# A change to a kernel

A Trainium2 kernel in raw Bass. Each change is traced through the code before it is run; then its result is given, and at the end why.

## The inputs

From the reference program:

~~~python
kernel_name = 'mk_prb_d2_jaxref_r8_28e499'
~~~

The reference program's inputs, by name, type and shape:

~~~text
L0_attn_x: float32 [32, 256, 128]
L0_attn_rms_w: float32 [128]
L0_attn_in_proj: float32 [128, 512]
L0_attn_conv_w: float32 [256, 4]
L0_attn_conv_b: float32 [256]
L0_attn_x_proj: float32 [256, 40]
L0_attn_dt_w: float32 [8, 256]
L0_attn_dt_b: float32 [256]
L0_attn_A_log: float32 [256, 16]
L0_attn_D: float32 [256]
L0_attn_out_proj: float32 [256, 128]
L0_ffn_Wr: float32 [128, 8]
L0_ffn_br: float32 [8]
L0_ffn_W1: float32 [8, 128, 512]
L0_ffn_b1: float32 [8, 512]
L0_ffn_W2: float32 [8, 512, 128]
L0_ffn_b2: float32 [8, 128]
L1_attn_Wq_down: float32 [128, 1024]
L1_attn_Wk_down: float32 [128, 1024]
L1_attn_Wv_down: float32 [128, 1024]
L1_attn_Wq_up_c: float32 [64, 4]
L1_attn_Wq_up_e: float32 [64, 4]
L1_attn_Wk_up_c: float32 [64, 4]
L1_attn_Wk_up_e: float32 [64, 4]
L1_attn_Wv_up: float32 [64, 8]
L1_attn_Wc: float32 [128, 128]
L1_ffn_wg: float32 [128, 128]
L1_ffn_we: float32 [128, 128, 128]
~~~

## The kernel

This version passes the check below. Parts that the changes do not touch are left out, as marked.

~~~python
from contextlib import ExitStack
import numpy as np
import concourse.bass as bass
from concourse import mybir
F32 = mybir.dt.float32
BF16 = mybir.dt.bfloat16
ALU = mybir.AluOpType
ACT = mybir.ActivationFunctionType
AX = mybir.AxisListType
P = 128
NTOK = 32 * 256
NT = NTOK // P
D = 128
L = 256
EPS = 1e-5
T0 = 512
J0 = T0 // P
IT0 = NTOK // T0
HALF = 2
S = 16
RANK = 8
E0 = 8
FB = 4
TOP_P = 0.8
B_AT, DT_AT = 64, 96
class Signal:
    def __init__(self, sem, per):
        self.sem, self.per = sem, per
    def at(self, c, k):
        return c * self.per + (2 * self.per + k)
def layer0(nc, ctx, t, dram, b_d):
    def sb(name, shape, dt=F32):
        return ctx.enter_context(nc.sbuf_tensor(name, shape, dt))
    def signal(name, per):
        return Signal(ctx.enter_context(nc.semaphore(name)), per)
    def sem(name):
        return ctx.enter_context(nc.semaphore(name))
    XC, XT = 6, (NT - J0) // 6
# ... lines 39 to 43 left out
    A = sb("A", [P, HALF, S]); Dp = sb("Dp", [P, HALF]); outproj = sb("outproj", [P, HALF, D])
# ... lines 45 to 49 left out
    XN = sb("XN", [P, J0, D]); XR = sb("XR", [P, J0, D]); xrT = sb("xrT", [P, T0])
# ... lines 51 to 63 left out
    dA = ctx.enter_context(nc.psum_tensor("dA", [P, HALF, T0], F32))
    UP = [ctx.enter_context(nc.psum_tensor(f"UP{i}", [P, 512], F32)) for i in range(2)]
    DN = ctx.enter_context(nc.psum_tensor("DN", [P, 512], F32))
    Cp = [ctx.enter_context(nc.psum_tensor(f"Cp{i}", [P, 512], F32)) for i in range(2)]
    FRO = ctx.enter_context(nc.psum_tensor("FRO", [P, 512], F32))
    front = signal("front", 11)
# ... lines 70 to 81 left out
    xn_ready = signal("xn_ready", 4); dbx_ready = signal("dbx_ready", S); y_init = signal("y_init", 1)
# ... lines 83 to 114 left out
    WD, WDT = flat[:, 0:3 * HEADS * LAT].rearrange("p (n c) -> p n c", n=3), flat[:, 3 * HEADS * LAT:4 * HEADS * LAT]
    BD = H[:].rearrange("p a b c -> p (a b c)")[:, 0:3 * 4 * DH].rearrange("p (n r h d) -> p n r h d", n=3, r=2, h=2)
# ... lines 117 to 126 left out
    FIRST, OTHERS = slice(0, J0), slice(J0, NT)
    STATS_END = 2 * XC
    PROJ0 = 8
    def pipeline(fore, start, slot, end, eng, between=lambda s: None, finish=None):
        def stage_and_slot(s, it, par, first=False):
            if finish is None:
                slot(s, it, par, first=first)
                fore(s, it + 1, 1 - par)
            else:
                fore(s, it + 1, 1 - par)
                slot(s, it, par, first=first)
                finish(s, it, False)
# ... lines 139 to 155 left out
    def _(sp):
# ... lines 157 to 172 left out
        def load_b(k, it, par):
            src = b_d[par if k < S // 2 else 1 - par]
            if k == S // 2:
                sp.wait_ge(b_stored.sem, b_stored.at(it + 1, 16))
                sp.sem_inc(sp_paced, 1)
            sp.wait_ge(dbx_ready.sem, dbx_ready.at(it, 2 * k - 2))
            pair = 2 * k % S
            sp.dma_start(Bs[:, k % 2], src[pair:pair + 2, :].unsqueeze(0).to_broadcast([P, 2, T0])).then_inc(b_loaded[k % 2].sem, 16)
        def slot(s, it, par, first=False, final=False):
            if s % 2 == 1 and not (final and s + 3 >= S):
                load_b((s + 3) // 2, it, par)
        def fore(s, n, q):
            if s == 9:
                sp.wait_ge(dt_copied.sem, dt_copied.at(n, 1))
                sp.dma_start(b_d[q], dtB[B_AT:B_AT + S, :]).then_inc(b_stored.sem, 16)
        def start():
            load_b(S // 2, -1, 1)
            load_b(S // 2 + 1, -1, 1)
        pipeline(fore, start, slot, lambda it, par: None, sp)
    LOADED = 16 * len(loads)
    @block.tensor
    def _(pe):
# ... lines 195 to 212 left out
        def up(e, it, par, blocks):
            q = par if e < E0 else 1 - par
            if e == E0 and blocks[0] == 0:
                pe.wait_ge(xT_copied.sem, xT_copied.at(it + 1, 1))
            for f in blocks:
                k = e * FB + f
                pe.wait_ge(relu_done.sem, relu_done.at(it, k - 1))
                nc.tensor.matmul(UP[k % 2][:], W1[:, e % E0, f * P:(f + 1) * P], xnT[:, q, :], start=True, stop=True).then_inc(upf.sem, 1)
        def down(e, it, tiles):
            if tiles[0] == 0:
                pe.wait_ge(relu_done.sem, relu_done.at(it, (e + 1) * FB))
                pe.wait_ge(acc_done.sem, acc_done.at(it, e))
            for j in tiles:
                for f in range(FB):
                    last = nc.tensor.matmul(DN[:, j * P:(j + 1) * P], hT[:, e % 2, f, j * P:(j + 1) * P], W2[:, e, f, :],
                                            start=(f == 0), stop=(f == FB - 1))
            if tiles[-1] == J0 - 1:
                last.then_inc(downf.sem, 1)
        def output(it, par, tiles, last_one=False):
            if tiles[0] == 0:
                if not last_one:
                    pe.wait_ge(gT_copied.sem, gT_copied.at(it + 1, 1))
                pe.wait_ge(yz_done.sem, yz_done.at(it, 1))
            for j in tiles:
                nc.tensor.matmul(FRO[:, j * P:(j + 1) * P], gT[:, par, :], b2[:, j, :], start=True, stop=False)
                for h in range(HALF):
                    last = nc.tensor.matmul(FRO[:, j * P:(j + 1) * P], y[:, par, h, j * P:(j + 1) * P], outproj[:, h, :],
                                            start=False, stop=(h == 1))
            if tiles[-1] == J0 - 1:
                last.then_inc(outf.sem, 1)
        def make_c(s, it, par):
            q = par if s < S else 1 - par
            if s == S:
                pe.wait_ge(cc_done.sem, cc_done.at(it + 1, 1))
            pe.wait_ge(prod_done.sem, prod_done.at(it, s - 1))
            nc.tensor.matmul(Cp[s % 2][:], sel[:, s % S, :], CC[:, q, :], start=True, stop=True).then_inc(cready.sem, 1)
        def start():
            pe.wait_ge(wloaded, 16 * (len(wloads) + J0))
            up(E0, -1, 1, range(FB))
            make_c(S, -1, 1)
        def slot(s, it, par, first=False, final=False):
            more_up = not (final and s == S - 2)
            if s % 2 == 1:
# ... lines 256 to 266 left out
        def fore(s, n, q):
            if s == 2:
                pe.wait_ge(xn_ready.sem, xn_ready.at(n, 2))
                pe.wait_ge(gT_copied.sem, gT_copied.at(n - 1, 1))
                pe.wait_ge(x_done.sem, x_done.at(n - 2, 1))
# ... lines 272 to 274 left out
            elif s == 3:
                pe.wait_ge(xn_ready.sem, xn_ready.at(n, 3))
                pe.wait_ge(xT_copied.sem, xT_copied.at(n, 1))
                for j in range(J0):
# ... lines 279 to 313 left out
        def between(s):
            if PROJ0 <= s < PROJ0 + 6:
                project((s - PROJ0) // 2, (s - PROJ0) % 2)
        pipeline(fore, start, slot, lambda it, par: output(it, par, range(J0), last_one=True), pe, between)
    @block.scalar
    def _(act):
# ... lines 320 to 323 left out
        def roots(tiles, stat_step, root_done):
            act.wait_ge(stat_step, 7)
            nc.scalar.activation(stats[:, tiles, 0], q1[:, tiles], ACT.Sqrt).then_inc(root_done, 1)
            act.wait_ge(stat_step, 15)
            nc.scalar.activation(stats[:, tiles, 0], q2[:, tiles], ACT.Sqrt).then_inc(root_done, 1)
        roots(FIRST, stat_step, root_done)
        act.wait_ge(prep, 1)
        def project(n, part):
            if part == 0:
                act.wait_ge(wT, n + 1)
                nc.scalar.copy(WDT, dA[:].rearrange("p h t -> p (h t)")).then_inc(wTc, 1)
                return
            act.wait_ge(wE, n + 1)
            e = Cp[0][:, 0:256].rearrange("p (b r d) -> p b r d", r=2, d=2 * DH)
            if n == 2:
                nc.scalar.copy(wvg[:, 0:P].rearrange("p (b d) -> p b d", b=8), e[:, :, 0, :]).then_inc(wTc, 1)
            else:
                nc.scalar.copy(t["wq" if n == 0 else "wk"][:].rearrange("p (b d) -> p b d", b=8), e[:, :, 0, :])
                nc.scalar.copy(t["wqr" if n == 0 else "wkr"][:].rearrange("p (b d) -> p b d", b=8), e[:, :, 1, :]).then_inc(wTc, 1)
        def between(s):
            if PROJ0 <= s < PROJ0 + 6:
                project((s - PROJ0) // 2, (s - PROJ0) % 2)
            if s == STATS_END:
                roots(OTHERS, stat_step2, root_done2)
        def make_da(s, it, par):
            q = par if s < S else 1 - par
            if s == S:
                act.wait_ge(delta_done.sem, delta_done.at(it + 1, 1))
            act.wait_ge(scan_done.sem, scan_done.at(it, s))
            for h in range(HALF):
                nc.scalar.activation(dA[:, h, :].rearrange("p (b l) -> p b l", l=L)[:, :, 1:L],
                                     delta[:, q, h, :].rearrange("p (b l) -> p b l", l=L)[:, :, 1:L],
                                     ACT.Exp, scale=A[:, h, s % S:s % S + 1]).then_inc(da_ready.sem, 1)
        def relus(e, it, blocks):
            for f in blocks:
                k = e * FB + f
                act.wait_ge(upf.sem, upf.at(it, k + 1))
                if f == 0:
                    act.wait_ge(downf.sem, downf.at(it, e - 1))
                nc.scalar.activation(hT[:, e % 2, f, :], UP[k % 2][:], ACT.Relu, bias=b1[:, e % E0, f:f + 1]).then_inc(relu_done.sem, 1)
        def start():
            relus(E0, -1, range(FB))
            act.wait_ge(blanked, 1)
            make_da(S, -1, 1)
        def slot(s, it, par, first=False, final=False):
            if s % 2 == 0 and not (final and s == S - 2):
                relus(s // 2 + 1, it, range(0, 2))
            if not (final and s + 1 >= S):
                make_da(s + 1, it, par)
        def finish(s, it, final):
            if s % 2 == 0 and not (final and s == S - 2):
                relus(s // 2 + 1, it, range(2, FB))
        def delta_input(h, n):
            if h == 0:
                act.wait_ge(xi_done.sem, xi_done.at(n, 1))
            act.wait_ge(front.sem, front.at(n, 9 + h))
            nc.scalar.activation(umax[:, h, :], FRO[:], ACT.Relu, bias=dtb[:, h:h + 1])
            nc.scalar.activation(soft[:, h, :], FRO[:], ACT.Abs, bias=dtb[:, h:h + 1]).then_inc(u_done.sem, 1)
# ... lines 382 to 429 left out
    def _(pool):
# ... lines 431 to 437 left out
        def make_dbx(s, it, par):
            q = par if s < S else 1 - par
            if s == S:
                pool.wait_ge(dx_done.sem, dx_done.at(it + 1, 1))
            k = s // 2
            pool.wait_ge(b_loaded[k % 2].sem, b_loaded[k % 2].at(it, 16 * (k // 2 + 1)))
            pool.wait_ge(scan_done.sem, scan_done.at(it, s - 1))
            nc.gpsimd.tensor_tensor(dBx[:, s % 2], dx[:, q], Bs[:, k % 2, s % 2, :].unsqueeze(1).to_broadcast([P, HALF, T0]),
                                    ALU.mult).then_inc(dbx_ready.sem, 1)
        def slot(s, it, par, first=False, final=False):
            if not (final and s + 1 >= S):
                make_dbx(s + 1, it, par)
        def fore(s, n, q):
            def wide(v):
                return v[:, bass.ds(n * J0, J0)].unsqueeze(2).to_broadcast([P, J0, D])
            xs = X[:, bass.ds(n * J0, J0), :]
            if s == 0:
# ... lines 455 to 457 left out
                pool.sem_inc(paced, 1)
                nc.gpsimd.tensor_tensor(XR[:], xs, wide(mean), ALU.subtract).then_inc(xn_ready.sem, 1)
                pool.wait_ge(xn_ready.sem, xn_ready.at(n, 1))
                nc.gpsimd.tensor_tensor(XN[:], XR[:], wide(rstd), ALU.mult).then_inc(xn_ready.sem, 1)
            elif s == 1:
                pool.wait_ge(xn_ready.sem, xn_ready.at(n, 2))
                nc.gpsimd.tensor_tensor(XR[:], XN[:], wide(rrms), ALU.mult).then_inc(xn_ready.sem, 1)
            elif s == 2:
                pool.wait_ge(x_done.sem, x_done.at(n - 2, 1))
                pool.sem_inc(paced, 1)
                nc.gpsimd.tensor_tensor(FF[:, q], XN[:], xs, ALU.add).then_inc(xn_ready.sem, 1)
            elif s == 11:
                other = pr[:].unsqueeze(2).to_broadcast([P, J0, E0, E0])
# ... lines 471 to 490 left out
    def _(dve):
# ... lines 492 to 494 left out
        def norms(tiles, stat_step, root_done):
            token_stats(nc, dve, tiles, stats, mean, rstd, q1, q2, stat_step, root_done)
            r, b = rstd[:, tiles], q2[:, tiles]
            dve.wait_ge(stat_step, 12)
            nc.vector.tensor_tensor(b, b, r, ALU.mult).then_inc(stat_step, 1)
            dve.wait_ge(stat_step, 13)
            nc.vector.tensor_tensor(b, b, r, ALU.mult).then_inc(stat_step, 1)
            dve.wait_ge(stat_step, 14)
            nc.vector.tensor_scalar(b, b, EPS, None, ALU.add).then_inc(stat_step, 1)
            inverse_root(nc, dve, rrms[:, tiles], b, stats[:, tiles, 0], stat_step, root_done, 15, 2)
# ... lines 505 to 530 left out
        def add(s, it, par):
            if s == 0:
                dve.wait_ge(y_init.sem, y_init.at(it, 1))
            dve.wait_ge(prod_done.sem, prod_done.at(it, s + 1))
            dve.wait_ge(add_done.sem, add_done.at(it, s))
            nc.vector.tensor_tensor(y[:, par], y[:, par], H[:, s % 2], ALU.add).then_inc(add_done.sem, 1)
        def close(it, par):
            add(S - 1, it, par)
            dve.wait_ge(add_done.sem, add_done.at(it, S))
            nc.vector.tensor_tensor(y[:, par], y[:, par], zs[:, par], ALU.mult).then_inc(yz_done.sem, 1)
        def store(it, par):
            dve.wait_ge(outf.sem, outf.at(it, 1))
            dve.wait_ge(acc_done.sem, acc_done.at(it, E0))
            nc.vector.tensor_tensor(X[:, bass.ds(it * J0, J0), :], FRO[:].rearrange("p (j d) -> p j d", d=D), FF[:, par],
                                    ALU.add).then_inc(x_done.sem, 1)
        def restatistic(it):
            dve.wait_ge(x_done.sem, x_done.at(it, 1))
            for j in range(J0):
                last = nc.vector.bn_stats(stats[:, bass.ds(it * J0 + j, 1), :].rearrange("p o s -> p (o s)"),
                                          X[:, bass.ds(it * J0 + j, 1), :].rearrange("p o d -> p (o d)"))
            last.then_inc(restat.sem, 1)
        def accumulate(e, it, par):
            dve.wait_ge(downf.sem, downf.at(it, e + 1))
            dve.wait_ge(acc_done.sem, acc_done.at(it, e))
            if e == 0:
                dve.wait_ge(xn_ready.sem, xn_ready.at(it, 4))
            for j in range(J0):
                last = nc.vector.scalar_tensor_tensor(FF[:, par, j, :], DN[:, j * P:(j + 1) * P], gate[:, par, j, e:e + 1],
                                                      FF[:, par, j, :], ALU.mult, ALU.add)
            last.then_inc(acc_done.sem, 1)
        def slot(s, it, par, first=False, final=False):
            dve.wait_ge(da_ready.sem, da_ready.at(it, 2 * s + 2))
            dve.wait_ge(dbx_ready.sem, dbx_ready.at(it, s + 1))
# ... lines 564 to 580 left out
        def end(it, par):
            accumulate(E0 - 1, it, par)
            close(it, par)
            store(it, par)
            restatistic(it)
        def seqs(ap):
            return ap.rearrange("p (b l) -> p b l", l=L)
        def over(v, n=E0):
            return v.unsqueeze(2).to_broadcast([P, J0, n])
        def fore(s, n, q):
            def gstep(ins, k):
                ins.then_inc(gate_step.sem, 1)
                dve.wait_ge(gate_step.sem, gate_step.at(n, k))
# ... lines 594 to 619 left out
            elif s == 10:
                dve.wait_ge(hi_done.sem, hi_done.at(n, 1))
                nc.vector.scalar_tensor_tensor(rest[:], hi[:], split[0:3 * S, 0:1], FRO[0:3 * S, :], ALU.mult, ALU.add).then_inc(rest_done.sem, 1)
            elif s == 11:
                dve.wait_ge(mid_done.sem, mid_done.at(n, 1))
                dve.wait_ge(cready.sem, cready.at(n - 2, S))
                nc.vector.scalar_tensor_tensor(CC[:, q, :], mid[:], split[0:3 * S, 1:2], rest[:], ALU.mult, ALU.add).then_inc(cc_done.sem, 1)
                dve.wait_ge(gexp.sem, gexp.at(n, 1))
                gstep(nc.vector.tensor_reduce(g4[:, 1, :], pe_[:], AX.X, ALU.add), 4)
# ... lines 629 to 652 left out
NSEQ = NTOK // L
HEADS, LAT, DH = 16, 64, 8
GROUPS = 4
HG = HEADS // GROUPS
TERMS = ((0, 0), (0, 1), (0, 2), (1, 0), (1, 1), (2, 0))
KQ = len(TERMS) * DH
SCALE = 1.0 / float(np.sqrt(DH))
E1, CAP = 128, 32
NSLOT = E1 * CAP
# ... lines 662 to 678 left out
def inverse_root(nc, dve, out, v, root, stat_step, root_done, k, r):
    dve.wait_ge(root_done, r)
    nc.vector.reciprocal(out, root).then_inc(stat_step, 1)
    dve.wait_ge(stat_step, k + 1)
    nc.vector.tensor_tensor(root, out, out, ALU.mult).then_inc(stat_step, 1)
    dve.wait_ge(stat_step, k + 2)
    nc.vector.tensor_tensor(root, root, v, ALU.mult).then_inc(stat_step, 1)
    dve.wait_ge(stat_step, k + 3)
    nc.vector.tensor_scalar(root, root, -0.5, 1.5, ALU.mult, ALU.add).then_inc(stat_step, 1)
    dve.wait_ge(stat_step, k + 4)
    nc.vector.tensor_tensor(out, out, root, ALU.mult).then_inc(stat_step, 1)
def layer1(nc, ctx, t, dram, scratch):
    def sb(name, shape, dt=F32):
        return ctx.enter_context(nc.sbuf_tensor(name, shape, dt))
    def signal(name, per):
        return Signal(ctx.enter_context(nc.semaphore(name)), per)
    def sem(name):
        return ctx.enter_context(nc.semaphore(name))
# ... lines 697 to 705 left out
    XN = sb("XN2", [P, 2, J1, D]); XM = sb("XM2", [P, J1, D]); xnT = sb("xnT2", [P, L])
    t1 = sb("t1", [P, 2, L]); t2 = sb("t2", [P, 2, L]); QK = sb("QK", [P, 2, L]); R1 = sb("R1", [P, 2, L])
    SPL = sb("SPL", [P, 3, 2, L], BF16)
    QS = [sb(f"QS{i}", [64, HEADS, L], BF16) for i in range(2)]
    KS = [sb(f"KS{i}", [64, HEADS, L], BF16) for i in range(2)]
    V = [sb(f"V{i}", [P, J1, HEADS, DH + 1]) for i in range(2)]; VN = sb("VN", [P, 2, J1, HEADS, DH])
    PT = sb("PT", [P, 2, 1536])
    OSB = sb("OSB", [P, GROUPS, L]); rec = sb("rec", [P, HEADS]); YN = sb("YN", [P, J1, HEADS, DH]); yT = sb("yT", [P, L])
    NM = sb("NM", [P, J1, HEADS]); NR = sb("NR", [P, J1, HEADS]); NMS = sb("NMS", [P, J1, P // HEADS, HEADS], BF16)
    NMT = sb("NMT", [3 * HEADS, L], BF16)
    mx = sb("mx", [P, J1, 8]); ix = sb("ix", [P, J1, 8], mybir.dt.uint32); ef = sb("ef", [P, J1, 2])
    MK = sb("MK", [P, J1, 2, P], BF16); cs = sb("cs", [P, 2, P]); loc = sb("loc", [P, J1, 2])
    zeros = sb("zeros", [P, 2 * NTOK * D // (P * NSEQ)])
    SS = [ctx.enter_context(nc.psum_tensor(f"SS{i}", [P, 1536], F32)) for i in range(2)]
    FR = ctx.enter_context(nc.psum_tensor("FR", [P, 512], F32))
    OT = ctx.enter_context(nc.psum_tensor("OT", [P, 2, L], F32))
    FRb = FR[:].bitcast(BF16)
    fr_x = signal("fr_x", 1); fr_vg = signal("fr_vg", 1); fr_qk = signal("fr_qk", 1); fr_rot = signal("fr_rot", 1)
    fr_route = signal("fr_route", 2); fr_nm = signal("fr_nm", 1); fr_o = signal("fr_o", 2); fr_y = signal("fr_y", 1)
    fr_wc = signal("fr_wc", 1); p1 = signal("p1", GROUPS); p2 = signal("p2", GROUPS); pv = signal("pv", GROUPS)
    xT_done = signal("xT_done", 1); v_done = signal("v_done", 1); part_done = signal("part_done", 2)
    nm_copied = signal("nm_copied", 1); exp_done = signal("exp_done", GROUPS); ot_copied = signal("ot_copied", 2)
    yT_done = signal("yT_done", 1)
    top = signal("top", 4); rope = signal("rope", 2); route = signal("route", 13); max_done = signal("max_done", 8)
    nm_step = signal("nm_step", 4); epi = signal("epi", 4); x_upd = signal("x_upd", 1)
    xn_ready = signal("xn_ready1", 2); rest = signal("rest1", 3); v_placed = signal("v_placed", 1)
    xn_stored = signal("xn_stored", 16); parts_out = signal("parts_out", 16); parts_in = [signal(f"parts_in{i}", 16 * 12) for i in range(2)]
    nm_out = signal("nm_out", 16); nm_in = signal("nm_in", 16)
    loaded = sem("loaded1"); stat_step = sem("stat_step1"); root_done = sem("root_done1"); we_loaded = sem("we_loaded")
# ... lines 735 to 741 left out
    LOADED = 16 * len(loads)
    parts_d, nm_d, xn_d, y_d = scratch["parts"], scratch["nm"], scratch["xn"], scratch["y"]
    def schedule(eng, norm=None, front=None, split=None, pass1=None, maxima=None, pass2=None, values=None, epilogue=None):
        def do(piece, *args):
            if piece is not None:
                piece(*args)
        def step(c, par, normed=True, fronted=True, passed1=True, passed2=True, closed=True):
            other = 1 - par
            for g in range(GROUPS):
                if passed1:
                    do(pass1, g, c + 1, other)
                if g == 0:
                    if fronted:
                        do(front, 0, c + 2, par)
                    if closed:
                        do(values, GROUPS - 1, c - 1, other)
                    if fronted:
                        do(front, 1, c + 2, par)
                if g == 1 and fronted:
                    do(front, 3, c + 2, par)
                if g == 2 and closed:
                    do(epilogue, 2, c - 1, other)
                if g == 3 and fronted:
                    do(front, 5, c + 2, par)
                if passed2:
                    do(pass2, g, c, par)
                if g == 0 and fronted:
                    do(front, 2, c + 2, par)
                if g == 1 and fronted:
                    do(split, 0, c + 2, par)
                if g == 1 and closed:
                    do(epilogue, 0, c - 1, other)
                if g == 2:
                    if closed:
                        do(epilogue, 3, c - 1, other)
                    if normed:
                        do(norm, c + 3, other)
                if g == 3 and passed1:
                    do(maxima, c + 1, other)
                if passed2 and g:
                    do(values, g - 1, c, par)
                if g == 1:
                    if closed:
                        do(epilogue, 1, c - 1, other)
                    if fronted:
                        do(split, 1, c + 2, par)
                if g == 2 and fronted:
                    do(front, 4, c + 2, par)
        do(norm, 0, 0)
        step(-2, 0, passed1=False, passed2=False, closed=False)
        step(-1, 1, passed2=False, closed=False)
        step(0, 0, closed=False)
        with eng.Fori(0, NSEQ // 2 - 2) as i:
            for k in range(2):
                step(i * 2 + (1 + k), 1 - k)
        step(NSEQ - 3, 1, normed=False)
        step(NSEQ - 2, 0, normed=False, fronted=False)
        step(NSEQ - 1, 1, normed=False, fronted=False, passed1=False)
        step(NSEQ, 0, normed=False, fronted=False, passed1=False, passed2=False)
    @block.sync
    def _(sp):
        for dst, src in loads:
            sp.dma_start(dst, src, allow_slow_non_contiguous=True).then_inc(loaded, 16)
        sp.wait_ge(poolset, 2)
        sp.wait_ge(stat_step, 1)
        sp.sem_inc(xn_stored.sem, 32)
        sp.sem_inc(parts_out.sem, 32)
        for half in range(2):
            sp.sem_inc(parts_in[half].sem, 2 * 16 * 12)
        sp.sem_inc(nm_out.sem, 32)
        sp.sem_inc(nm_in.sem, 32)
        def norm(c, par):
            sp.wait_ge(xn_ready.sem, xn_ready.at(c, 2))
            sp.dma_start(xn_d.rearrange("(i p) d -> p i d", p=P)[:, bass.ds(c * J1, J1), :], XN[:, par]).then_inc(xn_stored.sem, 16)
            sp.dma_start(WE[:, bass.ds(c * (E1 // NSEQ), E1 // NSEQ), :],
                         dram["L1_ffn_we"].rearrange("e d f -> d e f")[:, bass.ds(c * (E1 // NSEQ), E1 // NSEQ), :]).then_inc(we_loaded, 16)
            sp.dma_start(y_d.rearrange("(p c r) d -> p c (r d)", p=P, c=NSEQ)[:, bass.ds(c, 1), :],
                         zeros[:].unsqueeze(1)).then_inc(yzero, 16)
        def load(half, c, par):
            sp.wait_ge(p2.sem, p2.at(c - 2, 2 * half + 2))
            heads = slice(half * HEADS // 2, (half + 1) * HEADS // 2)
            src = parts_d[par].rearrange("(h d) (r q t) -> d r q h t", d=DH, r=3, q=2)
            for n, term in enumerate(TERMS):
                for q, dst in enumerate((QS, KS)):
                    sp.dma_start(dst[par][DH * n:DH * n + DH, heads, :], src[:, term[q], q, heads, :]).then_inc(parts_in[half].sem, 16)
        def split(k, c, par):
            if k == 1:
                sp.wait_ge(rest.sem, rest.at(c, 3))
                for half in range(2):
                    sp.wait_ge(parts_in[half].sem, parts_in[half].at(c - 2, 16 * 12))
                sp.dma_start(parts_d[par], SPL[:].rearrange("p r q t -> p (r q t)")).then_inc(parts_out.sem, 16)
        def front(k, c, par):
            if k == 4:
                sp.wait_ge(parts_out.sem, parts_out.at(c, 16))
                load(0, c, par)
        def maxima(c, par):
            sp.wait_ge(nm_copied.sem, nm_copied.at(c, 1))
            sp.wait_ge(nm_in.sem, nm_in.at(c - 1, 16))
            sp.dma_start(nm_d[par], NMT[:]).then_inc(nm_out.sem, 16)
            sp.wait_ge(nm_out.sem, nm_out.at(c, 16))
            sp.dma_start(QS[par][KQ:KQ + 3, :, :], nm_d[par].rearrange("(r h) t -> r h t", r=3)).then_inc(nm_in.sem, 16)
        def pass1(g, c, par):
            if g == 0:
                load(1, c, par)
        schedule(sp, norm=norm, front=front, split=split, pass1=pass1, maxima=maxima)
        sp.wait_ge(xn_stored.sem, xn_stored.at(NSEQ - 1, 16))
        sp.wait_ge(nm_in.sem, nm_in.at(NSEQ - 1, 16))
        sp.wait_ge(we_loaded, 16 * NSEQ)
        sp.wait_ge(yzero, 16 * NSEQ)
    @block.tensor
    def _(pe):
        for s in (fr_x, fr_vg, fr_qk, fr_rot, fr_route, fr_nm, fr_o, fr_y, fr_wc, p1, p2, pv):
            pe.sem_inc(s.sem, 2 * s.per)
        pe.wait_ge(loaded, LOADED)
        pe.wait_ge(poolset, 2)
        pe.wait_ge(stat_step, 1)
        def front(k, c, par):
            if k == 0:
                pe.wait_ge(nm_copied.sem, nm_copied.at(c - 2, 1))
                pe.wait_ge(route.sem, route.at(c - 1, 10))
                pe.wait_ge(xn_ready.sem, xn_ready.at(c, 2))
                for j in range(J1):
                    last = nc.tensor.transpose(FR[:, j * P:(j + 1) * P], XN[:, par, j, :], ident[:])
                last.then_inc(fr_x.sem, 1)
            elif k == 1:
                pe.wait_ge(xT_done.sem, xT_done.at(c, 1))
                for j in range(J1):
                    last = nc.tensor.matmul(FR[:, 2 * j * P:2 * (j + 1) * P], xnT[:, j * P:(j + 1) * P], wvg[:], start=True, stop=True)
                last.then_inc(fr_vg.sem, 1)
            elif k == 2:
                pe.wait_ge(v_done.sem, v_done.at(c, 1))
                pe.wait_ge(top.sem, top.at(c, 4))
                for q, w in enumerate((wq, wk)):
                    last = nc.tensor.matmul(FR[:, q * L:(q + 1) * L], w[:], xnT[:], start=True, stop=True)
                last.then_inc(fr_qk.sem, 1)
            elif k == 3:
                pe.wait_ge(rope.sem, rope.at(c, 1))
                for q, w in enumerate((wqr, wkr)):
                    last = nc.tensor.matmul(FR[:, q * L:(q + 1) * L], w[:], xnT[:], start=True, stop=True)
                last.then_inc(fr_rot.sem, 1)
            else:
                j = k - 4
                if j == 0:
                    pe.wait_ge(rope.sem, rope.at(c, 2))
                    pe.wait_ge(x_upd.sem, x_upd.at(c - 3, 1))
                    pe.wait_ge(route.sem, route.at(c, 4))
                else:
                    pe.wait_ge(route.sem, route.at(c, 6))
                rhs = MK[:, j, :, :].rearrange("p c e -> p (c e)")
                nc.tensor.matmul(FR[:, 0:2 * P], tri[:], rhs, start=True, stop=True)
                nc.tensor.matmul(FR[:, 2 * P:4 * P], ones[:], rhs, start=True, stop=True).then_inc(fr_route.sem, 1)
        def pass1(g, c, par):
            S_ = SS[1]
            if g % 2 == 0:
                pe.wait_ge(parts_in[g // 2].sem, parts_in[g // 2].at(c, 16 * 12))
            pe.wait_ge(max_done.sem, max_done.at(c, 2 * g))
            nc.tensor.matmul(S_[:, 0:512], identb[:], maskq[:].rearrange("p a b -> p (a b)"), start=True, stop=False)
            for j in range(HG):
                h = HG * g + j
                nc.tensor.matmul(S_[:, j * P:(j + 1) * P], QS[par][0:KQ, h, 0:P], KS[par][0:KQ, h, 0:P], start=False, stop=(j == HG - 1))
            for b in range(2):
                bank = S_[:, 512 * (b + 1):512 * (b + 2)]
                for j in range(2):
                    h = HG * g + 2 * b + j
                    nc.tensor.matmul(bank[:, j * L:(j + 1) * L], QS[par][0:KQ, h, P:L], KS[par][0:KQ, h, :], start=(j == 0), stop=False)
                last = nc.tensor.matmul(bank.rearrange("p (j k) -> p j k", j=2)[:, :, P:L], identb[:], maskq[:, 0:2, :], start=False, stop=True)
            last.then_inc(p1.sem, 1)
        def maxima(c, par):
            pe.wait_ge(nm_step.sem, nm_step.at(c, 4))
            if isinstance(c, int) and c == NSEQ - 1:
                pe.wait_ge(x_upd.sem, x_upd.at(c - 2, 1))
            else:
                pe.wait_ge(route.sem, route.at(c + 1, 10))
            for j in range(J1):
                last = nc.tensor.transpose(FRb[:, j * P:(j + 1) * P], NMS[:, j, :, :].rearrange("p r h -> p (r h)"), identb[:])
            last.then_inc(fr_nm.sem, 1)
        def values(g, c, par):
# ... lines 919 to 924 left out
            for j in range(HG):
                h, rows = HG * g + j, slice(32 * j, 32 * j + DH + 1)
                nc.tensor.matmul(OT[rows, g % 2, :], V[par][:, 0, h, :], PT[:, g % 2, j * L:(j + 1) * L],
                                 start=True, stop=False, tile_position=(0, 32 * j))
                last = nc.tensor.matmul(OT[rows, g % 2, P:L], V[par][:, 1, h, :], PT[:, g % 2, 1024 + j * P:1024 + (j + 1) * P],
                                        start=False, stop=True, tile_position=(0, 32 * j))
            last.then_inc(pv.sem, 1)
        def pass2(g, c, par):
            S_ = SS[0]
# ... lines 934 to 936 left out
            for b in range(2):
                bank = S_[:, 512 * b:512 * (b + 1)]
                for j in range(2):
                    h = HG * g + 2 * b + j
                    nc.tensor.matmul(bank[:, j * L:(j + 1) * L], KS[par][0:KQ + 3, h, 0:P], QS[par][0:KQ + 3, h, :], start=(j == 0), stop=False)
                nc.tensor.matmul(bank.rearrange("p (j q) -> p j q", j=2)[:, :, 0:P], identb[:], maskk[:, 0:2, :], start=False, stop=True)
            nc.tensor.matmul(S_[:, 1024:1536], identb[:], maskk[:].rearrange("p a b -> p (a b)"), start=True, stop=False)
            for j in range(HG):
                h = HG * g + j
                last = nc.tensor.matmul(S_[:, 1024 + j * P:1024 + (j + 1) * P], KS[par][0:KQ + 3, h, P:L], QS[par][0:KQ + 3, h, P:L],
                                        start=False, stop=(j == HG - 1))
            last.then_inc(p2.sem, 1)
        def epilogue(k, c, par):
            if k < J1:
                if k == 0:
                    pe.wait_ge(ot_copied.sem, ot_copied.at(c, 2))
                    if not isinstance(c, int) or c < NSEQ - 3:
                        pe.wait_ge(rope.sem, rope.at(c + 3, 2))
                    elif c < NSEQ - 1:
# ... lines 956 to 958 left out
                else:
                    pe.wait_ge(epi.sem, epi.at(c, 2))
                for g in range(GROUPS):
                    last = nc.tensor.transpose(FR[:, g * P:(g + 1) * P], OSB[:, g, k * P:(k + 1) * P], ident[:])
                last.then_inc(fr_o.sem, 1)
# ... lines 964 to 968 left out
            else:
# ... lines 970 to 972 left out
                last.then_inc(fr_wc.sem, 1)
        schedule(pe, front=front, pass1=pass1, maxima=maxima, pass2=pass2, values=values, epilogue=epilogue)
    @block.scalar
    def _(act):
# ... lines 977 to 981 left out
        def front(k, c, par):
            if k == 0:
                act.wait_ge(fr_x.sem, fr_x.at(c, 1))
                act.wait_ge(fr_rot.sem, fr_rot.at(c - 1, 1))
                nc.scalar.copy(xnT[:], FR[:, 0:L]).then_inc(xT_done.sem, 1)
            elif k == 1:
                act.wait_ge(fr_vg.sem, fr_vg.at(c, 1))
                act.wait_ge(v_placed.sem, v_placed.at(c - 2, 1))
                vg = FR[:].rearrange("p (j v h d) -> p j v h d", j=J1, v=2, d=DH)
                nc.scalar.copy(VN[:, par], vg[:, :, 0, :, :]).then_inc(v_done.sem, 1)
        def split(k, c, par):
            act.wait_ge(rest.sem, rest.at(c, 1 + k))
            if k == 0:
                act.wait_ge(parts_out.sem, parts_out.at(c - 1, 16))
            nc.scalar.copy(SPL[:, k], (QK if k == 0 else R1)[:]).then_inc(part_done.sem, 1)
        def maxima(c, par):
            act.wait_ge(fr_nm.sem, fr_nm.at(c, 1))
            act.wait_ge(nm_out.sem, nm_out.at(c - 1, 16))
            nc.scalar.copy(NMT[:], FRb[0:3 * HEADS, 0:L]).then_inc(nm_copied.sem, 1)
        def pass2(g, c, par):
            act.wait_ge(p2.sem, p2.at(c, g + 1))
            act.wait_ge(pv.sem, pv.at(c, g - 1))
            nc.scalar.activation(PT[:, g % 2, :], SS[0][:], ACT.Exp, scale=SCALE).then_inc(exp_done.sem, 1)
        def values(g, c, par):
            if g % 2 == 1:
                k = g // 2
                act.wait_ge(pv.sem, pv.at(c, 2 * k + 2))
                act.wait_ge(fr_o.sem, fr_o.at(c - 1, 2))
                nc.scalar.copy(OSB[:, 2 * k:2 * k + 2, :], OT[:]).then_inc(ot_copied.sem, 1)
        def epilogue(k, c, par):
            if k == 2:
                act.wait_ge(fr_y.sem, fr_y.at(c, 1))
                act.wait_ge(fr_wc.sem, fr_wc.at(c - 1, 1))
                nc.scalar.copy(yT[:], FR[:, 0:L]).then_inc(yT_done.sem, 1)
        schedule(act, front=front, split=split, maxima=maxima, pass2=pass2, values=values, epilogue=epilogue)
    @block.gpsimd
    def _(pool):
        pool.sem_inc(xn_ready.sem, 2 * xn_ready.per)
        pool.sem_inc(rest.sem, 2 * rest.per)
        pool.sem_inc(v_placed.sem, 2)
        nc.gpsimd.memset(zeros[:], 0.0)
        nc.gpsimd.memset(ones[:], 1.0)
        nc.gpsimd.memset(carry[:], 0.0)
        for i in range(2):
            nc.gpsimd.memset(V[i][:], 1.0).then_inc(poolset, 1)
        pool.wait_ge(stat_step, 12)
        def norm(c, par):
            def wide(v):
                return v[:, bass.ds(c * J1, J1)].unsqueeze(2).to_broadcast([P, J1, D])
            pool.wait_ge(fr_x.sem, fr_x.at(c - 2, 1))
            pool.wait_ge(xn_stored.sem, xn_stored.at(c - 2, 16))
            nc.gpsimd.tensor_tensor(XM[:], X[:, bass.ds(c * J1, J1), :], wide(mean), ALU.subtract).then_inc(xn_ready.sem, 1)
            pool.wait_ge(xn_ready.sem, xn_ready.at(c, 1))
            nc.gpsimd.tensor_tensor(XN[:, par], XM[:], wide(rstd), ALU.mult).then_inc(xn_ready.sem, 1)
        def split(k, c, par):
            if k == 0:
                pool.wait_ge(rope.sem, rope.at(c, 2))
                nc.gpsimd.tensor_tensor(QK[:], t1[:], t2[:], ALU.add).then_inc(rest.sem, 1)
                pool.wait_ge(part_done.sem, part_done.at(c, 1))
                nc.gpsimd.tensor_tensor(R1[:], QK[:], SPL[:, 0], ALU.subtract).then_inc(rest.sem, 1)
            else:
                pool.wait_ge(part_done.sem, part_done.at(c, 2))
                nc.gpsimd.tensor_tensor(SPL[:, 2], R1[:], SPL[:, 1], ALU.subtract).then_inc(rest.sem, 1)
        def pass2(g, c, par):
            if g == 0:
                pool.wait_ge(v_done.sem, v_done.at(c, 1))
                pool.wait_ge(pv.sem, pv.at(c - 2, GROUPS))
                pool.sem_inc(pool_paced, 1)
                nc.gpsimd.tensor_copy(V[par][:, :, :, 0:DH], VN[:, par]).then_inc(v_placed.sem, 1)
        schedule(pool, norm=norm, split=split, pass2=pass2)
    @block.vector
    def _(dve):
        for s in (top, rope, route, max_done, nm_step, epi, x_upd):
            dve.sem_inc(s.sem, 2 * s.per)
        nc.vector.memset(OT[:], 0.0)
        nc.vector.memset(NMS[:], 0.0)
        for i in range(2):
            nc.vector.memset(KS[i][32:64], 1.0)
        dve.sem_inc(stat_step, 1)
        token_stats(nc, dve, slice(0, NT), stats, mean, rstd, q1, q2, stat_step, root_done)
        dve.wait_ge(poolset, 2)
        def step(ins, c, k):
            ins.then_inc(route.sem, 1)
            dve.wait_ge(route.sem, route.at(c, k))
        def front(k, c, par):
            fr = FR[:].rearrange("p (q t) -> p q t", q=2)
            tiles = bass.ds(c * J1, J1)
            wide = lambda v: v[:].unsqueeze(1).to_broadcast([P, 2, L])
            if k == 1:
                dve.wait_ge(fr_vg.sem, fr_vg.at(c, 1))
                dve.wait_ge(v_done.sem, v_done.at(c, 1))
                dve.wait_ge(route.sem, route.at(c - 1, 13))
                dve.sem_inc(paced, 1)
                for j in range(J1):
                    nc.vector.max(mx[:, j, :], FR[:, (2 * j + 1) * P:(2 * j + 2) * P]).then_inc(top.sem, 1)
                dve.wait_ge(top.sem, top.at(c, J1))
                dve.sem_inc(paced, 1)
                for j in range(J1):
                    nc.vector.max_index(ix[:, j, :], mx[:, j, :], FR[:, (2 * j + 1) * P:(2 * j + 2) * P]).then_inc(top.sem, 1)
            elif k == 2:
                dve.wait_ge(fr_qk.sem, fr_qk.at(c, 1))
                dve.wait_ge(rest.sem, rest.at(c - 1, 1))
                nc.vector.tensor_tensor(t1[:], fr, wide(cos), ALU.mult).then_inc(rope.sem, 1)
            elif k == 3:
                dve.wait_ge(fr_rot.sem, fr_rot.at(c, 1))
                nc.vector.tensor_tensor(t2[:], fr, wide(sin), ALU.mult).then_inc(rope.sem, 1)
                dve.wait_ge(top.sem, top.at(c, 2 * J1))
                step(nc.vector.tensor_copy(ef[:], ix[:, :, 0:2]), c, 1)
                step(nc.vector.tensor_copy(EF[:, tiles, :], ef[:]), c, 2)
                step(nc.vector.tensor_copy(EU[:, tiles, :], ix[:, :, 0:2]), c, 3)
                nc.vector.tensor_tensor(MK[:], iota[:].unsqueeze(1).unsqueeze(1).to_broadcast([P, J1, 2, P]),
                                        ef[:].unsqueeze(3).to_broadcast([P, J1, 2, P]), ALU.is_equal).then_inc(route.sem, 1)
            elif k >= 4:
                j = k - 4
                dve.wait_ge(fr_route.sem, fr_route.at(c, j + 1))
                fv = FR[:].rearrange("p (s e) -> p s e", e=P)
                n = 4 + 4 * j
                step(nc.vector.tensor_tensor(cs[:], fv[:, 0:2, :], carry[:], ALU.add), c, n + 1)
                step(nc.vector.tensor_tensor(carry[:], fv[:, 2:4, :], carry[:], ALU.add), c, n + 2)
                step(nc.vector.tensor_tensor(cs[:], cs[:], MK[:, j, :, :], ALU.mult), c, n + 3)
                step(nc.vector.tensor_reduce(loc[:, j, :], cs[:], AX.X, ALU.add), c, n + 4)
                if j == J1 - 1:
                    nc.vector.tensor_copy(LG[:, tiles, :], mx[:, :, 0:2])
                    nc.vector.tensor_copy(LOC[:, tiles, :], loc[:]).then_inc(route.sem, 1)
        def pass1(g, c, par):
            dve.wait_ge(p1.sem, p1.at(c, g + 1))
            if g == 0:
                dve.wait_ge(nm_step.sem, nm_step.at(c - 1, 4))
            nc.vector.tensor_reduce(NM[:, 0, HG * g:HG * g + HG], SS[1][:, 0:512].rearrange("p (h k) -> p h k", h=HG),
                                    AX.X, ALU.max, negate=True).then_inc(max_done.sem, 1)
            nc.vector.tensor_reduce(NM[:, 1, HG * g:HG * g + HG], SS[1][:, 512:1536].rearrange("p (h k) -> p h k", h=HG),
                                    AX.X, ALU.max, negate=True).then_inc(max_done.sem, 1)
            if g == GROUPS - 1:
                dve.wait_ge(max_done.sem, max_done.at(c, 8))
                dve.wait_ge(fr_nm.sem, fr_nm.at(c - 1, 1))
                nc.vector.tensor_copy(NMS[:, :, 0, :], NM[:]).then_inc(nm_step.sem, 1)
                dve.wait_ge(nm_step.sem, nm_step.at(c, 1))
                nc.vector.tensor_tensor(NR[:], NM[:], NMS[:, :, 0, :], ALU.subtract).then_inc(nm_step.sem, 1)
                dve.wait_ge(nm_step.sem, nm_step.at(c, 2))
                nc.vector.tensor_copy(NMS[:, :, 1, :], NR[:]).then_inc(nm_step.sem, 1)
                dve.wait_ge(nm_step.sem, nm_step.at(c, 3))
                nc.vector.tensor_tensor(NMS[:, :, 2, :], NR[:], NMS[:, :, 1, :], ALU.subtract).then_inc(nm_step.sem, 1)
        def offsets(n):
            if n == 0:
                dve.wait_ge(route.sem, route.at(NSEQ - 1, 13))
            for i in range(n * NT // 8, (n + 1) * NT // 8):
                if i >= 2:
                    dve.wait_ge(offs, i - 1)
                nc.vector.scalar_tensor_tensor(junk[:, i % 2, :], iota[:], EF[:, i, 1:2], carry[:, 0, :], ALU.is_equal, ALU.mult,
                                               accum_out=off[:, i:i + 1]).then_inc(offs, 1)
        def epilogue(k, c, par):
            if isinstance(c, int) and c >= NSEQ - 3 and k != 2 and not (c == NSEQ - 3 and k == 0):
                offsets(3 * (c - NSEQ + 3) + min(k, 2) - 1)
            if k < J1:
# ... lines 1136 to 1149 left out
        schedule(dve, front=front, pass1=pass1, epilogue=epilogue)
        dve.wait_ge(offs, NT)
def experts1(nc, ctx, t, dram, scratch, out):
    def sb(name, shape, dt=F32):
        return ctx.enter_context(nc.sbuf_tensor(name, shape, dt))
    def sem(name):
        return ctx.enter_context(nc.semaphore(name))
    X, ident, WE, carry, iota = t["X"], t["ident"], t["WE"], t["carry"], t["iota"]
    EF, EU, LG, LOC = t["EF"], t["EU"], t["LG"], t["LOC"]
    xn_d, y_d = scratch["xn"], scratch["y"]
    U32 = mybir.dt.uint32
    NG = NSLOT // P
    NV = 2
    FAR = float(1 << 20)
    off = t["off"]
    W = sb("W", [P, NT, 2]); wd = sb("wd", [P, NT])
    VAL = sb("VAL", [P, NT, 2, NV], BF16)
    lo_u = sb("lo_u", [P, NT, 2], U32); hi_u = sb("hi_u", [P, NT, 2], U32)
    lo_e = sb("lo_e", [P, NT, 2]); hi_e = sb("hi_e", [P, NT, 2]); ok = sb("ok", [P, NT, 2])
    A = sb("A1", [P, 2, 2, 2, P], BF16); G = sb("G1", [P, 2, 4, NG], BF16); R = sb("R1c", [P, 2, 4, NV, NG], BF16)
    mhi = sb("mhi", [P, NG]); mlo = sb("mlo", [P, NG]); m1 = sb("m1", [P, NG]); m2 = sb("m2", [P, NG])
    gi = sb("gi", [P, NG], U32); si = sb("si", [P, NG], U32)
    XG = sb("XG", [P, NG, D]); XGT = sb("XGT", [P, 2, 4, P]); YB = sb("YB", [P, 2, 4, D])
    YC = sb("YC", [P, 2, 2, 8, D])
    MAP = ctx.enter_context(nc.psum_tensor("MAP", [P, 512], F32))
    TR = [ctx.enter_context(nc.psum_tensor(f"TR{i}", [P, 512], F32)) for i in range(2)]
    EO = [ctx.enter_context(nc.psum_tensor(f"EO{i}", [P, 512], F32)) for i in range(2)]
# ... lines 1177 to 1224 left out
    def _(act):
        act.wait_ge(bulk, 1)
        nc.scalar.activation(wd[:], wd[:], ACT.Exp).then_inc(gexp, 1)
        for b in range(8):
            act.wait_ge(transposed, b + 1)
            if b >= 2:
                act.wait_ge(applied, b - 1)
            nc.scalar.copy(XGT[:, b % 2].rearrange("p k q -> p (k q)"), TR[b % 2][:]).then_inc(tr_copied, 1)
    @block.gpsimd
    def _(pool):
# ... lines 1235 to 1246 left out
        for b in range(8):
            for k in range(4):
                g = 4 * b + k
                nc.gpsimd.indirect_dma_start(out=XG[:, g, :], out_offset=None, in_=xn_d, in_offset=bass.IndirectOffsetOnAxis(ap=gi[:, g:g + 1], axis=0),
                                             bounds_check=NTOK - 1, oob_is_err=False).then_inc(gathered[b], 16)
        for b in range(8):
            pool.wait_ge(copied, b + 1)
            for k in range(4):
                g = 4 * b + k
                nc.gpsimd.indirect_dma_start(out=y_d, out_offset=bass.IndirectOffsetOnAxis(ap=si[:, g:g + 1], axis=0), in_=YB[:, b % 2, k, :], in_offset=None,
                                             bounds_check=2 * NTOK - 1, oob_is_err=False).then_inc(scattered[b % 2], 16)
    @block.vector
    def _(dve):
        nc.vector.tensor_tensor(wd[:], LG[:, :, 1], LG[:, :, 0], ALU.subtract).then_inc(bulk, 1)
        n = [1]
        def step(ins):
            ins.then_inc(bulk, 1)
            n[0] += 1
            dve.wait_ge(bulk, n[0])
# ... lines 1266 to 1278 left out
            def wide(v, m):
                return v[:, 2 * i:2 * i + 2, :].rearrange("p i c -> p (i c)").unsqueeze(2).to_broadcast([P, 4, m])
# ... lines 1281 to 1285 left out
        def dstep(ins):
            ins.then_inc(decoded, 1)
            m[0] += 1
            dve.wait_ge(decoded, m[0])
# ... lines 1290 to 1316 left out
def constants():
# ... lines 1318 to 1326 left out
    c["c_tri8"] = np.tile(np.tril(np.ones((E0, E0), np.float32)).reshape(1, -1), (P, 1))
    split = np.zeros((P, 2), np.float32)
# ... lines 1329 to 1340 left out
    c["c_maskq"], c["c_maskk"] = np.tile(q, (1, HG)).astype(bf16), np.tile(q.T, (1, HG)).astype(bf16)
    c["c_tri"] = np.triu(np.ones((P, P), np.float32)).astype(bf16)
    c["c_iota"] = np.tile(np.arange(P, dtype=np.float32), (P, 1))
# ... lines 1344 to 1348 left out
def build(nc, dram, out):
    def scr(name, shape, dt):
        return nc.dram_tensor(name, shape, dt, kind="Internal").ap()
# ... lines 1352 to 1357 left out
    with ExitStack() as ctx:
        def sb(name, shape, dt=F32):
            return ctx.enter_context(nc.sbuf_tensor(name, shape, dt))
# ... lines 1361 to 1367 left out
        t.update(WE=sb("WE", [P, E1, D]), carry=sb("carry", [P, 2, P]), EF=sb("EF", [P, NT, 2]), EU=sb("EU", [P, NT, 2], U32),
                 LG=sb("LG", [P, NT, 2]), LOC=sb("LOC", [P, NT, 2]), off=sb("off", [P, NT]), iota=sb("iota", [P, P]))
# ... lines 1370 to 1373 left out
_INS = ['L0_attn_x', 'L0_attn_rms_w', 'L0_attn_in_proj', 'L0_attn_conv_w', 'L0_attn_conv_b', 'L0_attn_x_proj', 'L0_attn_dt_w',
# ... lines 1375 to 1377 left out
def kernel(**inputs):
# ... lines 1379 to 1384 left out
    for name, a in given.items():
        arrays[f"in_{name}"] = a
        dram[name] = nc.dram_tensor(f"in_{name}", a.shape, mybir.dt.from_np(a.dtype), kind="ExternalInput").ap()
    out = nc.dram_tensor("out_0", (NTOK, D), F32, kind="ExternalOutput").ap()
# ... lines 1389 to 1392 left out
~~~

## The check

Each version is built for the chip and then run in the instruction-level simulator with its race detector on. The run must end, and the outputs must be finite and agree with the reference within bounds. A version can fail by a data race, a semaphore race, a deadlock, NaN or inf, wrong values, a read of memory that it has not written, or a refusal by the build. The simulator fills memory that was never written with NaN and refuses most reads of bytes that still belong to an earlier tile. The race detector takes semaphore waits and drains, with what follows from them, as order. Queue order serves between TensorE's matmuls and transposes, except in the row-tile case below; on another engine it does not order a compute instruction's write after an earlier compute instruction's read, whatever the distance. It also counts as data races, when nothing orders them, two engines on one PSUM bank and 32-partition quadrant, reads included; two matmuls from different row tiles of one tiling mode into one bank and quadrant; and two Pool instructions in which different Q7 cores both read or both write the same 16 partitions, the cores being counted from each operand's start partition. A wait on an engine's compute instruction covers its earlier compute instructions. Most reads of SBUF or PSUM bytes last written under another tensor's name are refused, padding included.

## Change 1, to the kernel above

~~~diff
--- before.py
+++ after.py
@@ -787,9 +787,19 @@
                         do(split, 1, c + 2, par)
                 if g == 2 and fronted:
                     do(front, 4, c + 2, par)
-        do(norm, 0, 0)
-        step(-2, 0, passed1=False, passed2=False, closed=False)
-        step(-1, 1, passed2=False, closed=False)
+        for c in range(2):
+            do(norm, c, c)
+        for c in range(2):
+            for k in range(4):
+                do(front, k, c, c)
+            for k in range(2):
+                do(split, k, c, c)
+            for k in range(4, 6):
+                do(front, k, c, c)
+        for g in range(GROUPS):
+            do(pass1, g, 0, 0)
+        do(maxima, 0, 0)
+        do(norm, 2, 0)
         step(0, 0, closed=False)
         with eng.Fori(0, NSEQ // 2 - 2) as i:
             for k in range(2):
@@ -831,6 +841,8 @@
                     sp.wait_ge(parts_in[half].sem, parts_in[half].at(c - 2, 16 * 12))
                 sp.dma_start(parts_d[par], SPL[:].rearrange("p r q t -> p (r q t)")).then_inc(parts_out.sem, 16)
         def front(k, c, par):
+            if k == 5 and isinstance(c, int) and c == 0:
+                load(1, c, par)
             if k == 4:
                 sp.wait_ge(parts_out.sem, parts_out.at(c, 16))
                 load(0, c, par)
@@ -841,7 +853,7 @@
             sp.wait_ge(nm_out.sem, nm_out.at(c, 16))
             sp.dma_start(QS[par][KQ:KQ + 3, :, :], nm_d[par].rearrange("(r h) t -> r h t", r=3)).then_inc(nm_in.sem, 16)
         def pass1(g, c, par):
-            if g == 0:
+            if g == 0 and not (isinstance(c, int) and c == 0):
                 load(1, c, par)
         schedule(sp, norm=norm, front=front, split=split, pass1=pass1, maxima=maxima)
         sp.wait_ge(xn_stored.sem, xn_stored.at(NSEQ - 1, 16))
@@ -1028,6 +1040,7 @@
         def norm(c, par):
             def wide(v):
                 return v[:, bass.ds(c * J1, J1)].unsqueeze(2).to_broadcast([P, J1, D])
+            pool.wait_ge(xn_ready.sem, xn_ready.at(c - 1, 2))
             pool.wait_ge(fr_x.sem, fr_x.at(c - 2, 1))
             pool.wait_ge(xn_stored.sem, xn_stored.at(c - 2, 16))
             nc.gpsimd.tensor_tensor(XM[:], X[:, bass.ds(c * J1, J1), :], wide(mean), ALU.subtract).then_inc(xn_ready.sem, 1)
~~~

### Trace

1. The diff, hunk by hunk.
- Hunk 1 replaces `norm(0)`, `step(-2)` and `step(-1)` with a straight prologue on every engine. It touches the order of use of FR, XN, XM, xnT, SPL, parts_d, QS/KS, SS[1] and NMT.
- Hunk 2 adds `load(1, 0, 0)` to the SP `front` at k = 5, c = 0. It touches `parts_in[1]`, `parts_d[0]`, QS[0] and KS[0].
- Hunk 3 removes that load from the SP `pass1` for c = 0.
- Hunk 4 adds a Pool wait `xn_ready.at(c - 1, 2)` to `norm`, touching XM.

2. The two orders. `at(c, k)` = c·per + 2·per + k. J1 = 2 follows from `top` having per 4 with two loops over J1.
Old order: norm0, F0 F1 F3 F2 (the first group gives F0, F1, F2, then F3), split0, split1, norm1, F4, F5 for c = 0. Then step(-1): p1(0), F0-2(1), p1(1), F3, split0, split1, p1(2), norm2, F4(1), p1(3), F5(1), maxima(0).
New order: norm0, norm1; for c = 0, 1: F0-3, split0, split1, F4, F5; p1(0..3); maxima(0); norm2. The set of pieces is the same, so semaphore totals at entry to `step(0)` are unchanged.

3. Pool norm. `xn_ready` is primed to 4, assuming a zero start. norm0 waits at(-1,2) = 4, met by the prime. The subtract gives 5, the wait at(0,1) = 5 follows, the multiply gives 6. norm1 waits at(0,2) = 6, so its XM write follows the read of XM by norm0; the new line closes that pair. norm2 waits 8, `fr_x.at(0,1)` = 3 and `xn_stored.at(0,16)` = 48, which cover the PE and DMA readers of XN[:,0]. In the loop the wait at(c-1,2) is on Pool's own earlier multiply and is always reachable.

4. Does SP deadlock? Order: norm0 (waits 6), norm1 (waits 8), split1(0) (`rest.at(0,3)` = 9, `parts_in.at(-2,192)` = 192, primed 384), store to 48, F4(0) waits 48, load(0,0) waits `p2.at(-2,2)` = 2, load(1,0) waits 4, both within the prime of 8. split1(1) waits `rest.at(1,3)` = 12 and `parts_in.at(-1,192)` = 384, then stores parts_d[1], a different buffer from the one loads of c = 0 read. F4(1) waits `parts_out` 64, and load(0,1) waits `p2.at(-1,2)` = 6, primed. load(1,0) reads parts_d[0] after the wait for 48. No cycle.

5. Semaphore `xn_stored`. norm0's store and norm1's store are now separated on SP only by `xn_ready` 8. Both increment `xn_stored` by 16 from 32. Pool's norm2 waits for 48. Is the second store issued only after the first has completed? Pool's norm1 waits `xn_stored.at(-1,16)` = 32, the prime, so nothing orders store 1's issue after store 0's completion. The Trainium skill, "DMA: Bandwidth & Descriptors", states that with two DMAs in flight on one semaphore a wait can be filled by the later one's increments. In the old order, SP ran split1(0) before norm1, but that waits on `rest` and `parts_in`, not on `xn_stored`; F4(0)'s wait on `parts_out` 48 came after norm1. So the old order also has store 1 with no semaphore chain from store 0's completion. More generally store c follows Pool norm c, which waits on store c-2 only, so stores c-1 and c always overlap by that reckoning, unless a later DMA's completion is counted. That needs resolving: in steady state store c+1 is issued after `parts_out` waits for a DMA issued after store c on all 16 engines, and the same page says the increment is a strongly ordered write landing after earlier writes of that engine. That can cover steady state, but not old store 0 against store 1: the SPL store was issued between them without a wait. The hunk therefore adds no new kind of overlap, but the timing tightens, and the suspicion remains open as possible.

6. Semaphore `parts_in[0]`. load(0,0) adds 192, from 384 to 576; PE `pass1(0,0)` waits at(0,192) = 576. load(0,1) adds another 192 to the same semaphore. In the old order load(0,1) came at F4(1). Was it ordered behind PE's wait for 576? SP waited `parts_out` 64, from split1(1), from `rest` 12, from `rope.at(1,2)`, from `fr_rot.at(1,1)`, issued by PE after pass1(0,0) and its wait for 576. So it was ordered. In the new order PE runs all fronts for c = 1 before any pass1. SP's waits before load(0,1): `rest` 12, `parts_in` 384, `parts_out` 64, `p2` 6. None includes 576 on `parts_in[0]`. The chain behind `rest` 12 runs through PE F3(1), and PE has not waited on `parts_in` by then. PE reaches its wait for 576 only after F5(1), which needs `route.at(1,6)`, while SP issues load(0,1) as soon as the store lands. The 12 DMAs of load(0,1) thus increment `parts_in[0]` unordered with PE's wait for 576 and with load(0,0)'s completion. Different increments can meet that wait: a semaphore race.

7. `parts_in[1]`. load(1,0) brings 576. load(1,1) is issued in step(0) after SP maxima(0), which waits `nm_copied.at(0,1)`, behind `fr_nm`, behind PE pass1(2,0) and its wait for 576. That line orders it.

8. FR between c = 0 and c = 1. PE F0(1) waits `route.at(0,10)` = 36. DVE's last FR read in F5(0) is step n+2 with n = 8, which is count 10, so it is covered. F4(1) waits `rope.at(1,2)` and `route.at(1,4)`; F5(1) waits at(1,6). maxima(0) waits `route.at(1,10)`, which F5(1) supplies. F0(2) waits `nm_copied.at(0,1)`. Closed by these waits.

9. SPL, QK, t1. ACT split0(1) waits `parts_out.at(0,16)`; DVE F2(1) waits `rest.at(0,1)`. Pool's QK write for c = 1 follows its wait on `part_done.at(0,2)`, and R1 follows `part_done.at(1,1)`, behind `rest.at(1,1)`, an increment after the SPL[:,2] instruction. VN[:,1] waits `v_placed.at(-1,1)` = 2, primed. The priming lines 977 to 981 and the waits of `pass2` and `values` are left out and are not judged.

10. Weighing. No deadlock or engine-side data race is seen. The chain that put load(0,1) behind PE's wait `parts_in[0]` ≥ 576 is gone on every schedule. If the detector treated the `parts_out` 64 wait as covering earlier DMAs on the queue, the increments would be ordered and the version could pass; the check names only waits and drains as order. A data race on QS[0]/KS[0] would be a consequence. The `xn_stored` overlap is a further possible fault of the same class. The forecast is a semaphore race.

Verdict before the run: it fails with a semaphore race (chance of passing: 17 in 100).

### Result

The version failed with a semaphore race.

~~~text
SemaphoreRace: SP (I-5122) increments semaphore 196:parts_in0 from 576 to 592 and is not ordered after PE (I-5500)'s wait for it >= 576, which can be met by SP (I-5091) (incremented it to 400), SP (I-5092) (incremented it to 416), SP (I-5093) (incremented it to 432), SP (I-5094) (incremented it to 448), SP (I-5095) (incremented it to 464), SP (I-5096) (incremented it to 480), SP (I-5097) (incremented it to 496), SP (I-5098) (incremented it to 512), SP (I-5099) (incremented it to 528), SP (I-5100) (incremented it to 544), SP (I-5101) (incremented it to 560), SP (I-5102) (incremented it to 576) and also by SP (I-5092) (incremented it to 416), SP (I-5093) (incremented it to 432), SP (I-5094) (incremented it to 448), SP (I-5095) (incremented it to 464), SP (I-5096) (incremented it to 480), SP (I-5097) (incremented it to 496), SP (I-5098) (incremented it to 512), SP (I-5099) (incremented it t
~~~

## Trying a fix

Step 6 found it: `load(0, 1, 1)` takes `parts_in0` from 576 to 592 (I-5122) while PE (I-5500) counts I-5091 to I-5102. Each load must wait for its half's previous load. Step 5's stores on `xn_stored` get the same wait. The message's end is cut.

~~~diff
--- before.py
+++ after.py
@@ -823,4 +823,5 @@
         def norm(c, par):
             sp.wait_ge(xn_ready.sem, xn_ready.at(c, 2))
+            sp.wait_ge(xn_stored.sem, xn_stored.at(c - 1, 16))
             sp.dma_start(xn_d.rearrange("(i p) d -> p i d", p=P)[:, bass.ds(c * J1, J1), :], XN[:, par]).then_inc(xn_stored.sem, 16)
             sp.dma_start(WE[:, bass.ds(c * (E1 // NSEQ), E1 // NSEQ), :],
@@ -830,4 +831,5 @@
         def load(half, c, par):
             sp.wait_ge(p2.sem, p2.at(c - 2, 2 * half + 2))
+            sp.wait_ge(parts_in[half].sem, parts_in[half].at(c - 1, 16 * 12))
             heads = slice(half * HEADS // 2, (half + 1) * HEADS // 2)
             src = parts_d[par].rearrange("(h d) (r q t) -> d r q h t", d=DH, r=3, q=2)
~~~

SP now waits for 576 before `load(0, 1, 1)`, so its increments follow every one that PE's wait counted. The first loads wait for 384 and the first store for 32, both primed; later waits count only DMAs already issued by SP, so no cycle arises. No memory is added. The risk left is a second race in the new prologue, in left-out lines or on another semaphore, that the first report hid. Chance of passing: 81 in 100.

The patched version passed the check.

The pass bears out that the second load's increments lacked order, which the wait for the first load supplies; order after PE's wait would serve as well. The patched version was not run on a chip. "Each load must wait" is too broad: of the printed loads only `load(0, 1, 1)` lacked that order, so for this fault a wait there alone should do; that was not run. The patch cures the fault and keeps the new prologue. The `xn_stored` wait gives up overlap between the first two stores; no run tested that hunk alone.

## Why change 1 failed

For a wait for at least a count, an increment that the wait did not count, but that could stand in for one that it counted, must be ordered after the wait or after the increments that it counted. In the kernel before the change, PE ran `pass1(0, 0, 0)` before `front(3, 1, 1)`, so the chain `fr_rot`, `rope`, `rest` held the load back.

Whether a chip would be harmed is open. The Trainium skill, "DMA: Bandwidth & Descriptors", says a later DMA's increments can fill a shared semaphore's count before the earlier data has landed, which would let PE read stale QS[0] or KS[0]. The same page also says that a semaphore increment lands only after earlier writes of its DMA engine, so the wait for `parts_out` 64, whose store SP issued after the first load, may cover that load on the chip.

The trace in hindsight. Step 6 decided it, with the right semaphore, the value 576 and the lost chain through `fr_rot.at(1,1)`. Step 2's "F0 F1 F3 F2" is wrong, as its own bracket corrects: `step` runs `front` 2 at g == 0 and `front` 3 at g == 1. Step 5 is false in saying that in steady state a `parts_out` wait covers a DMA issued after store c: the `parts_out` DMA that `front` 4 waits for is issued by `split` 1 at g == 1, before the store of `norm` at g == 2. The wait that fits is `nm_out.at(c, 16)` in `maxima`, whose DMA is issued after that store. The verdict does not rest on either slip.

The `xn_stored` overlap of step 5 was also in the kernel before the change, which passed. The patched version orders those stores, so its pass does not show whether the check would have reported them in the new prologue, and it settles nothing about the chip. The doubt of step 10 is settled for the check: the wait for `parts_out` 64 did not order I-5122. Step 9 took the prime of `v_placed` from printed code and left the unprinted waits unjudged.

To carry over. When a pipeline's prologue is unrolled into a new order, check for each DMA semaphore that every increment which could stand in for one that a wait counts still follows, through a chain of waits, either that wait or the increments which it counts.
